# A change to a kernel

A Trainium2 kernel in raw Bass. Each change is traced through the code before it is run; then its result is given, and at the end why.

## The inputs

The reference program's inputs, by name, type and shape:

~~~text
x: float32 [128, 128, 256]
ctx_1024: float32 [128, 128, 256]
L0_attn_W_qkv: float32 [256, 768]
L0_attn_b_qkv: float32 [768]
L0_attn_W_proj: float32 [256, 256]
L0_attn_b_proj: float32 [256]
L0_xattn_Wi_w: float32 [8, 768]
L0_xattn_Wi_b: float32 [8]
L0_xattn_Wf_w: float32 [8, 768]
L0_xattn_Wf_b: float32 [8]
L0_xattn_gn_w: float32 [256]
L0_xattn_gn_b: float32 [256]
L0_ffn_W1: float32 [1024, 256]
L0_ffn_b1: float32 [1024]
L0_ffn_W2: float32 [256, 1024]
L0_ffn_b2: float32 [256]
L0_ffn_scale: float32 []
~~~

## The kernel

This version passes the check below. Parts that the changes do not touch are left out, as marked.

~~~python
from contextlib import ExitStack
import math
import numpy as np
import concourse.bass as bass
from concourse import mybir
F32 = mybir.dt.float32
BF16 = mybir.dt.bfloat16
F32R = mybir.dt.float32r
ACT = mybir.ActivationFunctionType
ALU = mybir.AluOpType
AX_X = mybir.AxisListType.X
P = 128
D = 256
S = 128
G = 4
N = G * S
KD = D // P
HID = 1024
KH = HID // P
HEADS = 8
HD = D // HEADS
R = 4
# ... lines 23 to 36 left out
    def at(self, it, k):
        return it * self.per + (self.base + k)
class Chain(Counter):
    def start(self, it):
        self.it, self.k = it, 0
    def link(self, eng, ins):
        self.k += 1
        ins.then_inc(self.h, 1)
        eng.wait_ge(self.h, self.at(self.it, self.k))
# ... lines 46 to 53 left out
def build(nc, x, ctx_in, W_qkv, b_qkv, W_proj, b_proj, Wi_w, Wi_b, Wf_w, Wf_b, gn_w, gn_b,
# ... lines 55 to 59 left out
    with ctx:
        def sb(name, shape, dt=F32):
            return ctx.enter_context(nc.sbuf_tensor(name, shape, dt))
# ... lines 63 to 65 left out
        def per_step(name, per, base=None):
            c = Counter(sem(name), per, 1 if base is None else base)
            if base is None:
                opened.append(c)
            return c
        ident = sb("ident", [P, P])
# ... lines 72 to 81 left out
        WgT = sb("WgT", [P, 4, 32])
        gbias = sb("gbias", [P, 1])
        W1h = sb("W1h", [P, KD, HID], F32R)
        W1l = sb("W1l", [P, KD, HID], F32R)
        W2f = sb("W2f", [P, KH, D])
# ... lines 87 to 94 left out
        onehot = sb("onehot", [P, HEADS, 32])
# ... lines 96 to 98 left out
        ones = sb("ones", [P, P])
        lntau = sb("lntau", [P, 1])
        xin = sb("xin", [P, G, D])
        xn1 = sb("xn1", [P, G, D])
# ... lines 103 to 109 left out
        nmx = sb("nmx", [P, G])
        psums = sb("psums", [P, G])
        rinv = sb("rinv", [P, G])
        PT = sb("PT", [P, N])
        pxT = sb("pxT", [P, KD, N])
        x2 = sb("x2", [P, G, D])
        xn2 = sb("xn2", [P, G, D])
        xn2T = sb("xn2T", [P, KD, N])
# ... lines 118 to 121 left out
        vc = sb("vc", [P, G, D])
        xg = sb("xg", [P, G, D])
        gate = sb("gate", [P, P])
        gabs = sb("gabs", [P, P])
        lsig = sb("lsig", [P, P])
        csum = sb("csum", [P, P])
# ... lines 128 to 131 left out
        parts = sb("parts", [96, 2, P], BF16)
# ... lines 133 to 140 stand in the diff
        cden = sb("cden", [P, G * HEADS])
        harg = sb("harg", [P, G * HEADS])
        hrs0 = sb("hrs0", [P, G * HEADS])
        htmp = sb("htmp", [P, G * HEADS])
# ... lines 145 to 151 stand in the diff
        Z = sb("Z", [P, KD, R, 32])
        Zo = sb("Zo", [P, KD, 32])
        E = sb("E", [P, P])
        T = sb("T", [P, 2, N])
        Ev = sb("Ev", [P, D])
        gT = sb("gT", [P, N])
        hs_all = sb("hs_all", [P, KH, N])
        ot = sb("ot", [P, G, D])
# ... lines 160 to 169 left out
        TAB = [bank("TA"), bank("TB")]
        UAB = [bank("UA"), bank("UB")]
        DD = bank("DD")
        QQ = bank("QQ")
        PV = bank("PV")
        GT = bank("GT")
# ... lines 176 to 181 stand in the diff
        wn = stage[:, 0:1536].rearrange("p (k e) -> p k e", k=KD)
# ... lines 183 to 186 left out
        wgn = xn1T[:, 0, :].rearrange("p n -> p n")
# ... lines 188 to 194 stand in the diff
        s_ident = sem("ident_made")
# ... lines 196 to 200 left out
        x_loaded = per_step("x_loaded", 16, 16)
        ctx_loaded = per_step("ctx_loaded", 16, 16)
        e_loaded = per_step("e_loaded", 16, 16)
        ev_loaded = per_step("ev_loaded", R * G * 16)
# ... lines 205 to 211 stand in the diff
        score_mm = per_step("score_mm", 1)
# ... lines 213 to 215 left out
        PT_mm = per_step("PT_mm", 1)
        px_mm = per_step("px_mm", 2)
        wv_mm = per_step("wv_mm", 2)
        em_mm = per_step("em_mm", 1)
        d_mm = per_step("d_mm", 2 * G)
        qk_mm = per_step("qk_mm", 2)
        pv_mm = per_step("pv_mm", G)
        ht_mm = per_step("ht_mm", G)
        down_mm = per_step("down_mm", G)
        gT_mm = per_step("gT_mm", 1)
# ... lines 226 to 232 stand in the diff
        sc_ok = per_step("sc_ok", 1)
        QKs_ok = per_step("QKs_ok", 8)
        h_ok = per_step("h_ok", KH)
        lnsig_ok = per_step("lnsig_ok", 1)
        probs_ok = per_step("probs_ok", 1)
        PT_ok = per_step("PT_ok", 1)
        px_ok = per_step("px_ok", 2)
        em_ok = per_step("em_ok", 1)
        dexp_ok = per_step("dexp_ok", 2 * G)
        HS_ok = per_step("HS_ok", G)
        HT_ok = per_step("HT_ok", G)
        sq_ok = per_step("sq_ok", G)
        gT_ok = per_step("gT_ok", 1)
        xf_ok = per_step("xf_ok", 1)
        hrs0_ok = per_step("hrs0_ok", 1)
# ... lines 248 to 254 stand in the diff
        xn3l_ok = per_step("xn3l_ok", 2)
        t_ok = per_step("t_ok", 2)
        y_ok = per_step("y_ok", 1)
        csum_ok = per_step("csum_ok", 1)
# ... lines 259 to 261 left out
        emT_ok = per_step("emT_ok", 1)
        zo_ok = per_step("zo_ok", 1)
        c_ok = per_step("c_ok", 2 * G)
        x2_ok = per_step("x2_ok", G)
        hred_ok = per_step("hred_ok", G)
        harg_ok = per_step("harg_ok", 1)
        x3_ok = per_step("x3_ok", 1)
        ot_ok = per_step("ot_ok", G)
        xb_ok = per_step("xb_ok", 1)
        vc_ok = per_step("vc_ok", 1)
        xg_ok = per_step("xg_ok", 1)
# ... lines 273 to 343 left out
        def _(pool):
# ... lines 345 to 378 left out
            pool.affine_select(out=v, in_=v, compare_op=ALU.not_equal, fill=1.0, base=0,
                               pattern=[[-4, 2], [-8, G], [-32, R]], channel_multiplier=1)
# ... lines 381 to 387 stand in the diff
            def step(it):
# ... lines 389 to 395 stand in the diff
                pool.wait_ge(xn_ok[1].h, xn_ok[1].at(it, 0))
                pool.wait_ge(xg_ok.h, xg_ok.at(it, 1))
                pool.tensor_tensor(x2[:, :, :], xin[:, :, :], cvp[:, :].unsqueeze(1).broadcast_to([P, G, D]),
                                   ALU.add).then_inc(xb_ok.h, 1)
                pool.wait_ge(hmean_ok.h, hmean_ok.at(it, 0))
                pool.wait_ge(pv_mm.h, pv_mm.at(it, 0))
# ... lines 402 to 411 left out
        def _(act):
            a = a_chain
            def ln_root(i, it):
                act.wait_ge(ve_ok[i].h, ve_ok[i].at(it, 1))
                a.link(act, act.activation(lv[i][:, :], ve[i][:, :], ACT.Ln))
                act.activation(rs0[i][:, :], lv[i][:, :], ACT.Exp, scale=-0.5).then_inc(rs0_ok[i].h, 1)
# ... lines 418 to 422 left out
            act.wait_ge(s_set_v, SETUP_V)
            def evac(it, mm, ok, banks, dst, free):
                for c in range(KD):
                    act.wait_ge(mm.h, mm.at(it, c + 1))
                    if c == 0:
                        for f in free:
                            act.wait_ge(f.h, f.at(it, f.per))
                    act.activation(dst[:, c, :], banks[c][:, :], ACT.Copy).then_inc(ok.h, 1)
# ... lines 431 to 437 stand in the diff
                act.wait_ge(qT_mm.h, qT_mm.at(it, m + 1))
                act.wait_ge(score_mm.h, score_mm.at(it, 1))
# ... lines 440 to 446 stand in the diff
            def step(it, last=False):
                a.start(it)
                for c in range(KD):
                    act.wait_ge(xn3T_mm.h, xn3T_mm.at(it, c + 1))
                    if c == 0:
                        act.wait_ge(down_mm.h, down_mm.at(it, 0))
# ... lines 453 to 472 stand in the diff
                    if t == 0:
                        act.wait_ge(c_ok.h, c_ok.at(it, 0))
                    for r in range(4):
                        act.activation(QKs[:, 2 * t:2 * t + 2, r::4, :],
                                       QKB[r][:, :].rearrange("p (b f i) -> p b f i", b=2, f=2), ACT.Copy)\
                            .then_inc(QKs_ok.h, 1)
                for i, hc in enumerate(ORDER):
# ... lines 480 to 483 left out
                    act.activation(hs_all[:, hc, :], UP[i % 4][:, :], ACT.Gelu, bias=b1c[:, hc:hc + 1])\
                        .then_inc(h_ok.h, 1)
# ... lines 486 to 488 left out
                def dexp(b, hf):
                    act.wait_ge(d_mm.h, d_mm.at(it, 2 * b + hf + 1))
                    act.wait_ge(c_ok.h, c_ok.at(it, max(2 * b + hf - 1, 0)))
                    act.activation(dx[hf], DB[hf][:, :], ACT.Exp)\
# ... lines 493 to 547 stand in the diff
            step(LAST, last=True)
        @block.vector
        def _(dve):
            v = v_chain
            setup = [0]
            def done(ins):
# ... lines 554 to 556 left out
            def ln_stats(i, X, link):
                for b in range(G):
                    ins = dve.bn_stats(stat[i][:, b, :], X[:, b, :])
                link(ins)
                ln_moments(i, link)
# ... lines 562 to 571 left out
            def ln_scale(i, link):
                link(dve.tensor_tensor(nt[i][:, :], rs0[i][:, :], rs0[i][:, :], ALU.mult))
                link(dve.tensor_tensor(nt[i][:, :], nt[i][:, :], ve[i][:, :], ALU.mult))
                link(dve.tensor_scalar(nt[i][:, :], nt[i][:, :], -0.5, 1.5, ALU.mult, ALU.add))
                link(dve.tensor_tensor(rs[i][:, :], nt[i][:, :], rs0[i][:, :], ALU.mult))
            def ln_apply(i, X, Xn):
                for b in range(G):
                    src, dst = X[:, b, :], Xn[:, b, :]
                    if i == 2:
                        src = src.rearrange("p (u c) -> p c u", c=CB)
                        dst = dst.rearrange("p (c u) -> p c u", c=CB)
                    ins = dve.tensor_scalar(dst, src, mean[i][:, b:b + 1], rs[i][:, b:b + 1], ALU.subtract, ALU.mult)
                ins.then_inc(xn_ok[i].h, 1)
# ... lines 585 to 644 left out
            def value_means(it, link):
                dve.wait_ge(ctx_loaded.h, ctx_loaded.at(it, 16))
                dve.wait_ge(vc_ok.h, vc_ok.at(it, 1))
                link(dve.tensor_reduce(hmean[:, :], ctxn[:, :, :].rearrange("p b (h d) -> p (b h) d", h=HEADS),
# ... lines 649 to 655 stand in the diff
                                                   rowterm[:, b:b + 1])
# ... lines 657 to 670 stand in the diff
                    ins = dve.tensor_scalar(Z[:, k, :, 0:32:4].rearrange("p r (b j) -> p r b j", j=2),
# ... lines 672 to 676 left out
                dve.tensor_copy(Zo[:, :, :].rearrange("p k (b x) -> p k b x", b=G)[:, :, :, 0:R],
                                tokens[:, :, :, 10:10 + 2 * R:2]).then_inc(zo_ok.h, 1)
                for c in range(KD):
                    dve.wait_ge(xn3h_ok.h, xn3h_ok.at(it, c + 1))
# ... lines 681 to 690 stand in the diff
                    dve.tensor_tensor(T[:, j, :].rearrange("p (b s) -> p b s", b=G),
# ... lines 692 to 697 stand in the diff
                    band_hi = v.mark(dve.tensor_scalar(band_b[:, :], sc[:, :], BANDS[3], None, ALU.is_gt))
                    dve.wait_ge(sel_mm.h, sel_mm.at(it, 1))
                    dve.tensor_copy(acs[:, :], DD[0:32, 0:2 * P]).then_inc(acs_ok.h, 1)
# ... lines 701 to 729 left out
                    dve.tensor_scalar(nmx[:, :], nmx[:, :], -1.0, None, ALU.mult).then_inc(y_ok.h, 1)
# ... lines 731 to 735 left out
                def o_out(b):
# ... lines 737 to 743 stand in the diff
                    dve.scalar_tensor_tensor(gT[:, :].rearrange("p (b s) -> p b s", b=G),
                                             GT[:, :].rearrange("p (b s) -> p b s", b=G), bias_row[:, 0:1],
                                             own_g[:, :].unsqueeze(2).broadcast_to([P, G, S]),
                                             ALU.add, ALU.mult).then_inc(gT_ok.h, 1)
# ... lines 748 to 752 left out
                def weigh_qk(b, hf):
# ... lines 754 to 761 stand in the diff
                    dve.wait_ge(HT_ok.h, HT_ok.at(it, b + 1))
# ... lines 763 to 768 left out
# ... lines 769 to 822 stand in the diff
                link(dve.tensor_scalar(hrs[:, :], hrs[:, :], -0.5, 1.5, ALU.mult, ALU.add))
# ... lines 824 to 828 left out
                dve.wait_ge(xg_ok.h, xg_ok.at(it, 1))
                dve.wait_ge(v.h, v.upto(normed))
                dve.tensor_tensor(x3[:, :, :], Ng[:, :, :], xg[:, :, :], ALU.add).then_inc(x3_ok.h, 1)
                dve.wait_ge(x3_ok.h, x3_ok.at(it, 1))
                for b in range(G):
# ... lines 834 to 843 stand in the diff
# ... lines 844 to 847 left out
        def _(pe):
            def transposes(it, src, banks, mm, waits, chunks=range(KD)):
                for w, k in waits:
                    pe.wait_ge(w.h, w.at(it, k))
                for c in chunks:
                    for b in range(G):
                        ins = pe.transpose(banks[c][:, b * S:(b + 1) * S], src[:, b, c * P:(c + 1) * P], ident[:, :])
# ... lines 855 to 866 stand in the diff
# ... lines 867 to 910 left out
            for i in range(4):
                pe.wait_ge(s_set_v, V_TAB + 6 + 2 * i if i < 2 else V_TAB + 7 + i)
                for kk in range(2):
                    for oc in range(KD):
                        src = w2p[i][:, oc * D + kk * P:oc * D + kk * P + P]
                        ins = pe.transpose(TAB[i % 2][:, kk * D + oc * P:kk * D + oc * P + P], src, ident[:, :])
# ... lines 917 to 924 stand in the diff
                    project_q(-1, m, k)
# ... lines 926 to 956 stand in the diff
                        ins = pe.matmul(GT[32 * r:32 * r + 32, :], Z[:, k, r, :], xn3T[:, k, :],
                                        start=(k == 0), stop=(k == 1))
                ins.then_inc(gram_mm.h, 1)
                def up(i):
                    hc = ORDER[i]
# ... lines 962 to 968 stand in the diff
                    for w, xt in ((W1h, xn3h), (W1l, xn3h), (W1h, xn3l)):
                        for k in range(KD):
                            if i == 0 and xt is xn3l:
                                pe.wait_ge(xn3l_ok.h, xn3l_ok.at(it, k + 1))
                            pe.matmul(UP[i % 4][:, :], w[:, k, hc * P:(hc + 1) * P], xt[:, k, :],
                                      start=(w is W1h and xt is xn3h and k == 0), stop=False)
                def up_adapter(j):
                    pe.wait_ge(t_ok.h, t_ok.at(it, j + 1))
                    if j == 0:
                        pe.wait_ge(e_loaded.h, e_loaded.at(it, 0))
# ... lines 979 to 981 left out
                def qk(t):
                    if t == 0:
                        pe.wait_ge(sc_ok.h, sc_ok.at(it, 1))
# ... lines 985 to 990 stand in the diff
                        tok = slice((2 * t + b) * S, (2 * t + b + 1) * S)
                        for f in range(2):
                            for r in range(4):
                                lane = slice(32 * r, 32 * r + 32)
                                ins = pe.matmul(QKB[r][:, (2 * b + f) * P:(2 * b + f + 1) * P],
                                                ctxT[lane, f, tok], xn2T[lane, f, tok], start=True, stop=True)
# ... lines 997 to 1002 stand in the diff
                    pe.matmul(DD[0:32, 0:P], sel_i[:, :], gate[:, :], start=True, stop=False)
                    pe.matmul(DD[0:32, 0:P], sel_nf[:, :], csum[:, :], start=False, stop=True)
                    pe.matmul(DD[0:32, P:2 * P], sel_f[:, :], csum[:, :], start=True, stop=True).then_inc(sel_mm.h, 1)
                for i in range(4, KH):
                    up(i)
                    if not last and i in (4, 6):
# ... lines 1009 to 1028 stand in the diff
                            ins = pe.matmul(GT[32 * c:32 * c + 32, :], Zo[:, k, :], hs_all[:, KD * c + k, :],
                                            start=(k == 0), stop=(k == 1))
                    ins.then_inc(gT_mm.h, 1)
                def adapt(b):
# ... lines 1033 to 1039 stand in the diff
                    for b in range(G):
# ... lines 1041 to 1043 left out
                def decay(b, hf):
                    k = 2 * b + hf
                    pe.wait_ge(dexp_ok.h, dexp_ok.at(it, max(k - 1, 0)))
                    if k == 0:
                        pe.wait_ge(QKs_ok.h, QKs_ok.at(it, 8))
                        pe.wait_ge(parts_ok.h, parts_ok.at(it, 1))
                    h0 = HEADS * b + 4 * hf
                    pe.matmul(DB[hf][:, :], parts[:, 0, :], pick[:, h0:h0 + 4].unsqueeze(2).broadcast_to([96, 4, P]),
                              start=True, stop=True)
                    pe.matmul(DB[hf][:, :], ident_h[:, :], later[:, :].unsqueeze(1).broadcast_to([P, 4, P]),
                              start=False, stop=True, skip_group_check=True)
                    for h in range(4):
                        ins = pe.matmul(DB[hf][:, h * P:(h + 1) * P], pick[:, h0 + h:h0 + h + 1].broadcast_to([96, P]), parts[:, 1, :],
# ... lines 1057 to 1133 stand in the diff
            step(LAST, last=True)
LOADS_A = 6
LOADS = 2 * KD + CB + 3
V_WT = 7 + 2 + 1
# ... lines 1138 to 1144 stand in the diff
    nc = bacc.Bacc("TRN2", target_bir_lowering=False, num_devices=1)
# ... lines 1146 to 1159 left out
~~~

## The check

Each version is built for the chip and then run in the instruction-level simulator with its race detector on. The run must end, and the outputs must be finite and agree with the reference within bounds. A version can fail by a data race, a semaphore race, a deadlock, NaN or inf, wrong values, a read of memory that it has not written, or a refusal by the build. The simulator fills memory that was never written with NaN and refuses most reads of bytes that still belong to an earlier tile.

## Change 1, to the kernel above

~~~diff
--- before.py
+++ after.py
@@ -133,8 +133,8 @@
         em = sb("em", [P, P])
         emT = sb("emT", [P, 32])
         dx = [qT[:, i, :] for i in range(2)]
-        C = sb("C", [P, HEADS, P])
-        HS = sb("HS", [P, 3 * P])
+        C = sb("C", [P, 2, HEADS, P])
+        HS = sb("HS", [P, 2, 3 * P])
         HT = sb("HT", [P, 2, 3 * P])
         sq = sb("sq", [P, D])
         v32 = sb("v32", [P, G * HEADS])
@@ -145,7 +145,7 @@
         hrs = sb("hrs", [P, G * HEADS])
         Ng = sb("Ng", [P, G, D])
         x3 = xg
-        xn3 = xn2
+        xn3 = sb("xn3", [P, G, D])
         xn3T = sb("xn3T", [P, KD, N])
         xn3h = sb("xn3h", [P, KD, N], F32R)
         xn3l = sb("xn3l", [P, KD, N], F32R)
@@ -176,6 +176,8 @@
         UP = UAB + [PV, TAB[1]]
         QKB = [TAB[0], QQ, GT, DD]
         DB = [DD, QQ]
+        PB = [PV, UAB[1]]
+        OB = [UAB[0], UAB[0], UAB[1], UAB[0]]
         w1n = [xn3T[:, :, :].rearrange("p a b -> p (a b)").rearrange("p (q d) -> p q d", q=4), vc[:, :, :]]
         w2n = [t[:, :, :].rearrange("p a b -> p (a b)") for t in (ctxT, qT)]
         stage = QKs[:, :, :, :].rearrange("p a b c -> p (a b c)")
@@ -188,7 +190,7 @@
         wg3 = xn2T[:, :, :].rearrange("p a b -> p (a b)")[0:16, 0:3 * D]
         bp_b = sc[:, 0:D]
         w1p = [t[:, 2 * j:2 * j + 2, :].rearrange("p a b -> p (a b)") for t in (Ng, ot) for j in range(2)]
-        w2p = [C[:, 4 * j:4 * j + 4, :].rearrange("p a b -> p (a b)") for j in range(2)] + [pxT[:, j, :] for j in range(2)]
+        w2p = [C[:, 0, 4 * j:4 * j + 4, :].rearrange("p a b -> p (a b)") for j in range(2)] + [pxT[:, j, :] for j in range(2)]
         s_load_a = sem("attention_weights_loaded")
         s_load = sem("other_weights_loaded")
         s_gbias = sem("gate_biases_loaded")
@@ -205,7 +207,7 @@
         stored = per_step("stored", 16)
         xn1T_mm = per_step("xn1T_mm", 2, 2)
         ctxT_mm = per_step("ctxT_mm", 2, 2)
-        xn2T_mm = per_step("xn2T_mm", 2, 2)
+        xn2T_mm = per_step("xn2T_mm", 2)
         qT_mm = per_step("qT_mm", 2, 2)
         gate_mm = per_step("gate_mm", 1)
         xn3T_mm = per_step("xn3T_mm", 2)
@@ -226,7 +228,7 @@
         adapt_mm = per_step("adapt_mm", G)
         xn1T_ok = per_step("xn1T_ok", 2, 2)
         ctxT_ok = per_step("ctxT_ok", 2, 2)
-        xn2T_ok = per_step("xn2T_ok", 2, 2)
+        xn2T_ok = per_step("xn2T_ok", 2)
         qT_ok = per_step("qT_ok", 2, 2)
         xn3T_ok = per_step("xn3T_ok", 2)
         xn3h_ok = per_step("xn3h_ok", 2)
@@ -248,7 +250,7 @@
         rs0_ok = [per_step("rs0_ok0", 1, 1), per_step("rs0_ok1", 1), per_step("rs0_ok2", 1)]
         ve_ok = [per_step("ve_ok0", 1, 1), per_step("ve_ok1", 1), per_step("ve_ok2", 1)]
         xn_ok = [per_step("xn1_ok", 1, 1), per_step("xn2_ok", 1), per_step("xn3_ok", 1)]
-        rowterm_ok = per_step("rowterm_ok", 1, 1)
+        rowterm_ok = per_step("rowterm_ok", 1)
         hmean_ok = per_step("hmean_ok", 1, 1)
         gate_ok = per_step("gate_ok", 1)
         z_ok = per_step("z_ok", 1)
@@ -381,7 +383,7 @@
             v = sel_g[:, :, :].rearrange("p b (c r) -> p b c r", c=CB)
             pool.affine_select(out=v, in_=v, compare_op=ALU.not_equal, fill=1.0, base=0,
                                pattern=[[-8, G], [-32, CB], [-1, R]], channel_multiplier=1)
-            for t in (WgT, x2, xn2, x3, Z, Zo, E, Ev, em):
+            for t in (WgT, x2, xn2, xn3, x3, Z, Zo, E, Ev, em):
                 pool.memset(t[tuple([slice(None)] * len(t.shape))], 0.0)
             pool.memset(gbias[:, :], 0.0).then_inc(s_zero, 1)
             pool.wait_ge(s_set_v, SETUP_V)
@@ -389,7 +391,7 @@
                 pool.wait_ge(x2_ok.h, x2_ok.at(it, 0))
                 pool.wait_ge(xn_ok[2].h, xn_ok[2].at(it, 0))
                 pool.wait_ge(xf_ok.h, xf_ok.at(it, 1))
-                pool.wait_ge(t_ok.h, t_ok.at(it, 2))
+                pool.wait_ge(xn3l_ok.h, xn3l_ok.at(it, 2))
                 pool.tensor_tensor(xg[:, :, :], x2[:, :, :], gnb_b[:, :].unsqueeze(1).broadcast_to([P, G, D]),
                                    ALU.add).then_inc(xg_ok.h, 1)
                 pool.wait_ge(x_loaded.h, x_loaded.at(it, 0))
@@ -431,7 +433,12 @@
             def evac_xn1T(it):
                 evac(it, xn1T_mm, xn1T_ok, TAB, xn1T, [score_mm])
             def evac_xn2T(it):
-                evac(it, xn2T_mm, xn2T_ok, TAB, xn2T, [gate_mm, qk_mm])
+                for c in range(KD):
+                    act.wait_ge(xn2T_mm.h, xn2T_mm.at(it, c + 1))
+                    if c == 0:
+                        act.wait_ge(gate_mm.h, gate_mm.at(it, 0))
+                        act.wait_ge(qk_mm.h, qk_mm.at(it, 0))
+                    act.activation(xn2T[:, c, :], DB[1 - c][:, :], ACT.Copy).then_inc(xn2T_ok.h, 1)
             def evac_ctxT(it):
                 evac(it, ctxT_mm, ctxT_ok, [QQ, DD], ctxT, [qk_mm])
             def evac_qT(it, m):
@@ -440,7 +447,6 @@
                 act.wait_ge(c_ok.h, c_ok.at(it, 2 * G))
                 act.activation(qT[:, m, :], TAB[m][:, :], ACT.Identity, bias=cq[:, m:m + 1]).then_inc(qT_ok.h, 1)
             evac_xn1T(-1)
-            evac_xn2T(-1)
             evac_ctxT(-1)
             evac_qT(-1, 0)
             evac_qT(-1, 1)
@@ -453,20 +459,21 @@
                     act.activation(xn3T[:, c, :], (QQ, DD)[c][:, :], ACT.Copy).then_inc(xn3T_ok.h, 1)
                 for c in range(KD):
                     act.activation(xn3h[:, c, :], (QQ, DD)[c][:, :], ACT.Copy).then_inc(xn3h_ok.h, 1)
+                act.wait_ge(x3_ok.h, x3_ok.at(it, 0))
+                act.wait_ge(stored.h, stored.at(it, 0))
+                act.activation(ot[:, :, :], x3[:, :, :], ACT.Copy).then_inc(xf_ok.h, 1)
                 if not last:
                     act.wait_ge(score_mm.h, score_mm.at(it, 1))
-                    act.wait_ge(rowterm_ok.h, rowterm_ok.at(it, 0))
+                    act.wait_ge(rowterm_ok.h, rowterm_ok.at(it, 1))
                     for b in range(G):
                         ins = act.activation(sc[:, b * S:(b + 1) * S], TAB[0][:, b * S:(b + 1) * S], ACT.Identity,
                                              bias=rowterm[:, b:b + 1], scale=SCALE)
                     ins.then_inc(sc_ok.h, 1)
+                    evac_xn2T(it)
                     act.wait_ge(gate_ok.h, gate_ok.at(it, 1))
                     a.link(act, act.activation(gabs[:, :], gate[:, :], ACT.Abs))
                     a.link(act, act.activation(lsig[:, :], gabs[:, :], ACT.Exp, scale=-1.0))
                     act.activation(gabs[:, :], lsig[:, :], ACT.Ln, bias=1.0).then_inc(lnsig_ok.h, 1)
-                act.wait_ge(x3_ok.h, x3_ok.at(it, 0))
-                act.wait_ge(stored.h, stored.at(it, 0))
-                act.activation(ot[:, :, :], x3[:, :, :], ACT.Copy).then_inc(xf_ok.h, 1)
                 act.preload_act_table(ACT.Gelu)
                 def keep_qk(t):
                     act.wait_ge(qk_mm.h, qk_mm.at(it, t + 1))
@@ -493,55 +500,61 @@
                         .then_inc(dexp_ok.h, 1)
                 def hs(b):
                     act.wait_ge(pv_mm.h, pv_mm.at(it, b + 1))
-                    act.activation(HS[:, :], PV[:, 0:3 * P], ACT.Copy).then_inc(HS_ok.h, 1)
+                    act.wait_ge(ht_mm.h, ht_mm.at(it, max(b - 1, 0)))
+                    act.activation(HS[:, b % 2, :], PB[b % 2][:, 0:3 * P], ACT.Copy).then_inc(HS_ok.h, 1)
                 def ht(b):
                     act.wait_ge(ht_mm.h, ht_mm.at(it, b + 1))
                     if b >= 2:
                         act.wait_ge(ng_ok.h, ng_ok.at(it, b - 1))
                         act.wait_ge(hred_ok.h, hred_ok.at(it, b - 1))
-                    act.activation(HT[:, b % 2, :], PV[:, 0:3 * P], ACT.Copy).then_inc(HT_ok.h, 1)
+                    act.activation(HT[:, b % 2, :], PB[b % 2][:, 0:3 * P], ACT.Copy).then_inc(HT_ok.h, 1)
                     act.wait_ge(HT_ok.h, HT_ok.at(it, b + 1))
                     act.wait_ge(hred_ok.h, hred_ok.at(it, b))
                     act.activation(sq[:, :], HT[:, b % 2, 0:D], ACT.Square).then_inc(sq_ok.h, 1)
-                act.wait_ge(y_ok.h, y_ok.at(it, 1))
-                for b in range(G):
-                    ins = act.activation(y[:, b * S:(b + 1) * S], y[:, b * S:(b + 1) * S], ACT.Exp,
-                                         bias=nmx[:, b:b + 1], accum_out=psums[:, b:b + 1])
-                ins.then_inc(probs_ok.h, 1)
-                dexp(0, 0)
+                def exps():
+                    act.wait_ge(y_ok.h, y_ok.at(it, 1))
+                    for b in range(G):
+                        ins = act.activation(y[:, b * S:(b + 1) * S], y[:, b * S:(b + 1) * S], ACT.Exp,
+                                             bias=nmx[:, b:b + 1], accum_out=psums[:, b:b + 1])
+                    ins.then_inc(probs_ok.h, 1)
+                def px_copy(m):
+                    act.wait_ge(px_mm.h, px_mm.at(it, m + 1))
+                    act.activation(pxT[:, m, :], TAB[m][:, :], ACT.Copy).then_inc(px_ok.h, 1)
+                def PT_copy():
+                    act.wait_ge(PT_mm.h, PT_mm.at(it, 1))
+                    act.activation(PT[:, :], TAB[1][:, :], ACT.Copy).then_inc(PT_ok.h, 1)
                 act.wait_ge(md_ok.h, md_ok.at(it, 1))
                 act.activation(em[0:32, :], em[0:32, :], ACT.Exp, scale=-1.0, bias=lntau[0:32, :]).then_inc(em_ok.h, 1)
+                dexp(0, 0)
                 dexp(0, 1)
-                act.wait_ge(PT_mm.h, PT_mm.at(it, 1))
-                act.activation(PT[:, :], TAB[1][:, :], ACT.Copy).then_inc(PT_ok.h, 1)
-                for m in range(KD):
-                    act.wait_ge(px_mm.h, px_mm.at(it, m + 1))
-                    act.activation(pxT[:, m, :], TAB[m][:, :], ACT.Copy).then_inc(px_ok.h, 1)
                 ln_root(0, it)
+                exps()
                 dexp(1, 0)
                 hs(0)
+                dexp(1, 1)
                 ht(0)
-                dexp(1, 1)
+                PT_copy()
                 dexp(2, 0)
-                ln_root(1, it)
                 hs(1)
                 dexp(2, 1)
+                px_copy(0)
                 ht(1)
+                px_copy(1)
                 dexp(3, 0)
                 hs(2)
+                dexp(3, 1)
                 ht(2)
-                dexp(3, 1)
-                evac_xn1T(it)
                 hs(3)
                 ht(3)
-                evac_xn2T(it)
                 act.wait_ge(harg_ok.h, harg_ok.at(it, 1))
                 a.link(act, act.activation(htmp[:, :], harg[:, :], ACT.Ln))
                 act.activation(hrs0[:, :], htmp[:, :], ACT.Exp, scale=-0.5).then_inc(hrs0_ok.h, 1)
+                evac_xn1T(it)
                 evac_ctxT(it)
+                ln_root(2, it)
                 evac_qT(it, 0)
-                ln_root(2, it)
                 evac_qT(it, 1)
+                ln_root(1, it)
                 a.end()
             with act.Fori(0, LAST) as it:
                 step(it)
@@ -649,7 +662,6 @@
                                        AX_X, ALU.add))
                 dve.tensor_scalar(hmean[:, :], hmean[:, :], 1.0 / HD, None, ALU.mult).then_inc(hmean_ok.h, 1)
             def row_terms(it, link):
-                dve.wait_ge(sc_ok.h, sc_ok.at(it, 1))
                 for b in range(G):
                     product = (sc, band_a)[b // 2][:, (b % 2) * D:(b % 2) * D + D]
                     ins = dve.tensor_tensor_reduce(product, xn1[:, b, :], wrow[:, :], 1.0, 0.0, ALU.mult, ALU.add,
@@ -657,14 +669,10 @@
                 link(ins)
                 dve.tensor_scalar(rowterm[:, :], rowterm[:, :], c0[:, 0:1], None, ALU.add).then_inc(rowterm_ok.h, 1)
             value_means(-1, done)
-            row_terms(-1, done)
             assert setup[0] == SETUP_V, setup[0]
             def step(it, last=False):
                 v.start(it)
                 link = lambda ins: v.link(dve, ins)
-                if not last:
-                    dve.wait_ge(gate_mm.h, gate_mm.at(it, 1))
-                    dve.tensor_scalar(gate[:, :], GT[:, 0:P], gbias[:, 0:1], None, ALU.add).then_inc(gate_ok.h, 1)
                 dve.wait_ge(xn3T_ok.h, xn3T_ok.at(it, 2))
                 tokens = xn3T[:, :, :].rearrange("p k (b s) -> p k b s", b=G)
                 for k in range(KD):
@@ -681,10 +689,7 @@
                     dve.tensor_tensor(xn3l[:, c, :], xn3T[:, c, :], xn3h[:, c, :].bitcast(F32), ALU.subtract)\
                        .then_inc(xn3l_ok.h, 1)
                 if not last:
-                    dve.wait_ge(lnsig_ok.h, lnsig_ok.at(it, 1))
-                    link(dve.scalar_tensor_tensor(lsig[:, :], gate[:, :], 0.0, gabs[:, :], ALU.min, ALU.subtract))
-                    dve.tensor_tensor_scan(csum[:, :], ones[:, :], lsig[:, :], 0.0, ALU.mult, ALU.add)\
-                       .then_inc(csum_ok.h, 1)
+                    row_terms(it, link)
                 dve.wait_ge(gram_mm.h, gram_mm.at(it, 1))
                 dve.wait_ge(up_mm.h, up_mm.at(it, 0))
                 for j in range(2):
@@ -692,6 +697,14 @@
                                       GT[:, :].rearrange("p (b s) -> p b s", b=G),
                                       own_t[:, G * j:G * j + G].unsqueeze(2).broadcast_to([P, G, S]),
                                       ALU.mult).then_inc(t_ok.h, 1)
+                if not last:
+                    dve.wait_ge(gate_mm.h, gate_mm.at(it, 1))
+                    dve.tensor_scalar(gate[:, :], GT[:, 0:P], gbias[:, 0:1], None, ALU.add).then_inc(gate_ok.h, 1)
+                if not last:
+                    dve.wait_ge(lnsig_ok.h, lnsig_ok.at(it, 1))
+                    link(dve.scalar_tensor_tensor(lsig[:, :], gate[:, :], 0.0, gabs[:, :], ALU.min, ALU.subtract))
+                    dve.tensor_tensor_scan(csum[:, :], ones[:, :], lsig[:, :], 0.0, ALU.mult, ALU.add)\
+                       .then_inc(csum_ok.h, 1)
                 if not last:
                     dve.wait_ge(sc_ok.h, sc_ok.at(it, 1))
                     band_lo = v.mark(dve.tensor_scalar(band_a[:, :], sc[:, :], BANDS[0], 0.3, ALU.is_ge, ALU.mult))
@@ -737,7 +750,7 @@
                     dve.wait_ge(adapt_mm.h, adapt_mm.at(it, b + 1))
                     if b == 0:
                         dve.wait_ge(xf_ok.h, xf_ok.at(it, 1))
-                    dve.tensor_tensor(ot[:, b, :], UAB[b % 2][:, 0:D], ot[:, b, :], ALU.add).then_inc(ot_ok.h, 1)
+                    dve.tensor_tensor(ot[:, b, :], OB[b][:, 0:D], ot[:, b, :], ALU.add).then_inc(ot_ok.h, 1)
                 def gT_copy():
                     dve.wait_ge(gT_mm.h, gT_mm.at(it, 1))
                     dve.wait_ge(adapt_mm.h, adapt_mm.at(it, 0))
@@ -754,8 +767,8 @@
                     k = 2 * b + hf
                     dve.wait_ge(dexp_ok.h, dexp_ok.at(it, k + 1))
                     dve.wait_ge(QKs_ok.h, QKs_ok.at(it, 4 * (b // 2) + 4))
-                    dve.wait_ge(pv_mm.h, pv_mm.at(it, b))
-                    dve.tensor_tensor(C[:, 4 * hf:4 * hf + 4, :].rearrange("p h i -> p (h i)"), dx[hf],
+                    dve.wait_ge(pv_mm.h, pv_mm.at(it, max(b - 1, 0)))
+                    dve.tensor_tensor(C[:, b % 2, 4 * hf:4 * hf + 4, :].rearrange("p h i -> p (h i)"), dx[hf],
                                       QKs[:, b, 4 * hf:4 * hf + 4, :].rearrange("p h i -> p (h i)"), ALU.mult)\
                         .then_inc(c_ok.h, 1)
                 def head_sums(b):
@@ -769,54 +782,49 @@
                     dve.wait_ge(sq_ok.h, sq_ok.at(it, b + 1))
                     dve.tensor_reduce(v32[:, 8 * b:8 * b + 8], sq[:, :].rearrange("p (h d) -> p h d", h=HEADS),
                                       AX_X, ALU.add).then_inc(hred_ok.h, 1)
+                def add_x2(b):
+                    dve.wait_ge(wv_mm.h, wv_mm.at(it, b // 2 + 1))
+                    if b == 0:
+                        dve.wait_ge(xb_ok.h, xb_ok.at(it, 1))
+                    dve.scalar_tensor_tensor(x2[:, b, :], TAB[b // 2][:, (b % 2) * D:(b % 2) * D + D],
+                                             rinv[:, b:b + 1], x2[:, b, :], ALU.mult, ALU.add).then_inc(x2_ok.h, 1)
+                def apply0():
+                    dve.wait_ge(score_mm.h, score_mm.at(it, 1))
+                    dve.wait_ge(px_mm.h, px_mm.at(it, 2))
+                    ln_apply(0, xin, xn1)
+                dve.wait_ge(x_loaded.h, x_loaded.at(it, 16))
+                ln_stats(0, xin, link)
+                value_means(it, link)
                 weigh_qk(0, 0)
-                dve.wait_ge(probs_ok.h, probs_ok.at(it, 1))
-                link(dve.reciprocal(rinv[:, :], psums[:, :]))
-                gT_copy()
                 weigh_qk(0, 1)
                 dve.wait_ge(em_mm.h, em_mm.at(it, 1))
                 dve.tensor_copy(emT[:, :], GT[:, 0:32]).then_inc(emT_ok.h, 1)
-                dve.wait_ge(emT_ok.h, emT_ok.at(it, 1))
-                dve.wait_ge(x_loaded.h, x_loaded.at(it, 16))
-                ln_stats(0, xin, link)
-                o_out(0)
                 dve.wait_ge(rs0_ok[0].h, rs0_ok[0].at(it, 1))
                 ln_scale(0, link)
-                dve.wait_ge(score_mm.h, score_mm.at(it, 1))
-                dve.wait_ge(px_mm.h, px_mm.at(it, 2))
-                ln_apply(0, xin, xn1)
                 weigh_qk(1, 0)
-                dve.wait_ge(xb_ok.h, xb_ok.at(it, 1))
-                dve.wait_ge(xg_ok.h, xg_ok.at(it, 1))
-                for b in range(G):
-                    dve.wait_ge(wv_mm.h, wv_mm.at(it, b // 2 + 1))
-                    ins = dve.scalar_tensor_tensor(x2[:, b, :], TAB[b // 2][:, (b % 2) * D:(b % 2) * D + D],
-                                                   rinv[:, b:b + 1], x2[:, b, :], ALU.mult, ALU.add)
-                    ins.then_inc(x2_ok.h, 1)
+                gT_copy()
+                weigh_qk(1, 1)
                 head_sums(0)
-                weigh_qk(1, 1)
-                dve.wait_ge(x2_ok.h, x2_ok.at(it, G))
-                ln_stats(1, x2, link)
                 weigh_qk(2, 0)
-                value_means(it, link)
                 weigh_qk(2, 1)
+                o_out(0)
                 head_sums(1)
-                o_out(1)
-                row_terms(it, link)
+                dve.wait_ge(probs_ok.h, probs_ok.at(it, 1))
+                link(dve.reciprocal(rinv[:, :], psums[:, :]))
                 weigh_qk(3, 0)
-                dve.wait_ge(rs0_ok[1].h, rs0_ok[1].at(it, 1))
-                ln_scale(1, link)
                 weigh_qk(3, 1)
-                dve.wait_ge(e_loaded.h, e_loaded.at(it, 0))
-                dve.wait_ge(ev_loaded.h, ev_loaded.at(it, R * G * 16))
-                ln_apply(1, x2, xn2)
+                apply0()
                 head_sums(2)
+                add_x2(0)
+                add_x2(1)
                 head_sums(3)
                 dve.wait_ge(hred_ok.h, hred_ok.at(it, G))
                 link(dve.tensor_scalar(cden[:, :], cden[:, :], TAU * 1e-6, CLAMP, ALU.add, ALU.min))
                 link(dve.scalar_tensor_tensor(cden[:, :], cden[:, :], EPS, cden[:, :], ALU.mult, ALU.mult))
                 dve.scalar_tensor_tensor(harg[:, :], v32[:, :], 1.0 / HD, cden[:, :], ALU.mult, ALU.add)\
                    .then_inc(harg_ok.h, 1)
+                add_x2(2)
+                add_x2(3)
                 dve.wait_ge(hrs0_ok.h, hrs0_ok.at(it, 1))
                 link(dve.tensor_tensor(hrs[:, :], hrs0[:, :], hrs0[:, :], ALU.mult))
                 link(dve.tensor_tensor(hrs[:, :], hrs[:, :], harg[:, :], ALU.mult))
@@ -834,10 +842,19 @@
                     ins = dve.bn_stats(stat[2][:, b, :], x3[:, b, :])
                 link(ins)
                 ln_moments(2, link)
+                o_out(1)
                 dve.wait_ge(rs0_ok[2].h, rs0_ok[2].at(it, 1))
                 ln_scale(2, link)
+                dve.wait_ge(xn3T_mm.h, xn3T_mm.at(it, 2))
+                dve.wait_ge(e_loaded.h, e_loaded.at(it, 0))
+                dve.wait_ge(ev_loaded.h, ev_loaded.at(it, R * G * 16))
+                ln_apply(2, x3, xn3)
+                dve.wait_ge(x2_ok.h, x2_ok.at(it, G))
+                ln_stats(1, x2, link)
+                dve.wait_ge(rs0_ok[1].h, rs0_ok[1].at(it, 1))
+                ln_scale(1, link)
                 dve.wait_ge(xn2T_mm.h, xn2T_mm.at(it, 2))
-                ln_apply(2, x3, xn3)
+                ln_apply(1, x2, xn2)
                 o_out(2)
                 o_out(3)
                 v.end()
@@ -855,12 +872,12 @@
                     ins.then_inc(mm.h, 1)
             def turn_xn1(it):
                 transposes(it, xn1, TAB, xn1T_mm, [(xn_ok[0], 1), (x2_ok, G)])
-            def turn_xn2(it, c):
-                transposes(it, xn2, TAB, xn2T_mm, [(xn_ok[1], 1), (xn1T_ok, 2)], [c])
+            def turn_xn2(it):
+                transposes(it, xn2, [QQ, DD], xn2T_mm, [(xn_ok[1], 0), (xn3h_ok, 2)])
             def turn_ctx(it):
                 transposes(it, ctxn, [QQ, DD], ctxT_mm, [(ctx_loaded, 16), (dexp_ok, 2 * G), (c_ok, 2 * G)])
             def project_q(it, m, k):
-                pe.wait_ge(xn2T_ok.h, xn2T_ok.at(it, m + 1))
+                pe.wait_ge(xn1T_ok.h, xn1T_ok.at(it, 2))
                 ins = pe.matmul(TAB[m][:, :], A_w[:, k, m * P:(m + 1) * P], xn1T[:, k, :],
                                 start=(k == 0), stop=(k == 1))
                 if k == 1:
@@ -917,8 +934,6 @@
                 ins.then_inc(s_set_pe, 1)
             pe.wait_ge(s_set_v, SETUP_V)
             turn_xn1(-1)
-            turn_xn2(-1, 0)
-            turn_xn2(-1, 1)
             turn_ctx(-1)
             for m in range(KD):
                 for k in range(KD):
@@ -926,31 +941,27 @@
             def step(it, last=False):
                 pe.wait_ge(emT_ok.h, emT_ok.at(it, 0))
                 pe.wait_ge(gT_ok.h, gT_ok.at(it, 0))
-                pe.wait_ge(xn2T_ok.h, xn2T_ok.at(it, 0))
                 pe.wait_ge(ctxT_ok.h, ctxT_ok.at(it, 0))
-                if not last:
+                pe.wait_ge(qT_ok.h, qT_ok.at(it, 0))
+                def gates():
+                    pe.wait_ge(xn2T_ok.h, xn2T_ok.at(it, 2))
+                    pe.wait_ge(t_ok.h, t_ok.at(it, 2))
                     for k in range(4):
                         src = xn2T if k < 2 else ctxT
                         for b in range(G):
                             ins = pe.matmul(GT[32 * b:32 * b + 32, 0:S], WgT[:, k, :], src[:, k % 2, b * S:(b + 1) * S],
                                             start=(k == 0), stop=(k == 3))
                     ins.then_inc(gate_mm.h, 1)
-                pe.wait_ge(qT_ok.h, qT_ok.at(it, 0))
                 def score(b):
                     for k in range(KD):
                         ins = pe.matmul(TAB[0][:, b * S:(b + 1) * S], qT[:, k, b * S:(b + 1) * S],
                                         xn1T[:, k, b * S:(b + 1) * S], start=(k == 0), stop=(k == 1))
                     return ins
-                if not last:
-                    for b in range(1):
-                        score(b)
                 transposes(it, xn3, [QQ, DD], xn3T_mm, [(xn_ok[2], 0)])
                 if not last:
-                    for b in range(1, G):
+                    for b in range(G):
                         ins = score(b)
                     ins.then_inc(score_mm.h, 1)
-                if not last:
-                    pe.wait_ge(gate_ok.h, gate_ok.at(it, 1))
                 pe.wait_ge(z_ok.h, z_ok.at(it, 1))
                 for k in range(KD):
                     for r in range(R):
@@ -962,7 +973,7 @@
                     if i == 0:
                         pe.wait_ge(ot_ok.h, ot_ok.at(it, 0))
                         pe.wait_ge(xn3h_ok.h, xn3h_ok.at(it, 2))
-                    elif i == 2:
+                    elif i == 1:
                         pe.wait_ge(HT_ok.h, HT_ok.at(it, 0))
                     elif i >= 4:
                         pe.wait_ge(h_ok.h, h_ok.at(it, i - 3))
@@ -985,6 +996,7 @@
                         pe.wait_ge(xn3h_ok.h, xn3h_ok.at(it, 2))
                         pe.wait_ge(t_ok.h, t_ok.at(it, 2))
                         pe.wait_ge(acs_ok.h, acs_ok.at(it, 1))
+                        pe.wait_ge(gate_ok.h, gate_ok.at(it, 1))
                     else:
                         pe.wait_ge(QKs_ok.h, QKs_ok.at(it, 4))
                     for b in range(2):
@@ -997,6 +1009,10 @@
                     ins.then_inc(qk_mm.h, 1)
                 for i in range(4):
                     up(i)
+                    if i == 0 and not last:
+                        turn_xn2(it)
+                    elif i == 1 and not last:
+                        gates()
                 up_adapter(0)
                 if not last:
                     pe.wait_ge(csum_ok.h, csum_ok.at(it, 1))
@@ -1009,20 +1025,22 @@
                         qk(i // 2 - 2)
                 up_adapter(1)
                 def down(b):
-                    if b >= 2:
-                        pe.wait_ge(ot_ok.h, ot_ok.at(it, b - 1))
+                    if b == 1 or b == 3:
+                        pe.wait_ge(ot_ok.h, ot_ok.at(it, (b + 1) // 2))
+                    elif b == 2 and not last:
+                        pe.wait_ge(HT_ok.h, HT_ok.at(it, G))
                     for i, k in enumerate(ORDER):
                         if b == 0 and i >= 4:
                             pe.wait_ge(h_ok.h, h_ok.at(it, i + 1))
                         elif b == 0 and i == 0:
                             pe.wait_ge(h_ok.h, h_ok.at(it, 5))
-                        ins = pe.matmul(UAB[b % 2][:, 0:D], hs_all[:, k, b * S:(b + 1) * S], W2f[:, k, :],
+                        ins = pe.matmul(OB[b][:, 0:D], hs_all[:, k, b * S:(b + 1) * S], W2f[:, k, :],
                                         start=(i == 0), stop=(i == KH - 1))
                     ins.then_inc(down_mm.h, 1)
                 def low_rank():
                     pe.wait_ge(zo_ok.h, zo_ok.at(it, 1))
                     if not last:
-                        pe.wait_ge(QKs_ok.h, QKs_ok.at(it, 8))
+                        pe.wait_ge(emT_ok.h, emT_ok.at(it, 1))
                     pe.wait_ge(h_ok.h, h_ok.at(it, KH))
                     for k in range(KD):
                         for c in range(CB):
@@ -1033,7 +1051,7 @@
                     if b == 0:
                         pe.wait_ge(gT_ok.h, gT_ok.at(it, 1))
                         pe.wait_ge(ev_loaded.h, ev_loaded.at(it, R * G * 16))
-                    pe.matmul(UAB[b % 2][:, 0:D], gT[:, b * S:(b + 1) * S], Ev[:, :], start=False, stop=True,
+                    pe.matmul(OB[b][:, 0:D], gT[:, b * S:(b + 1) * S], Ev[:, :], start=False, stop=True,
                               skip_group_check=True).then_inc(adapt_mm.h, 1)
                 if last:
                     low_rank()
@@ -1057,77 +1075,87 @@
                                         start=False, stop=True, skip_group_check=True)
                     ins.then_inc(d_mm.h, 1)
                 def pv(b):
-                    pe.wait_ge(HT_ok.h, HT_ok.at(it, b))
+                    pe.wait_ge(HT_ok.h, HT_ok.at(it, max(b - 1, 0)))
                     pe.wait_ge(c_ok.h, c_ok.at(it, 2 * b + 2))
                     if b == 0:
                         pe.wait_ge(vc_ok.h, vc_ok.at(it, 1))
+                    elif b == 1:
+                        pe.wait_ge(h_ok.h, h_ok.at(it, 6))
+                    bank = PB[b % 2]
                     for h in range(HEADS):
                         q = 32 * (h % 4)
-                        pe.matmul(PV[q:q + 32, 2 * P:3 * P], onehot[:, h, :], C[:, h, :],
+                        pe.matmul(bank[q:q + 32, 2 * P:3 * P], onehot[:, h, :], C[:, b % 2, h, :],
                                   start=(h < 4), stop=(h >= 4))
                     for h in range(HEADS):
                         q = 32 * (h % 4)
-                        ins = pe.matmul(PV[q:q + 32, (h // 4) * P:(h // 4 + 1) * P], vc[:, b, HD * h:HD * h + HD],
-                                        C[:, h, :], start=True, stop=True)
+                        ins = pe.matmul(bank[q:q + 32, (h // 4) * P:(h // 4 + 1) * P], vc[:, b, HD * h:HD * h + HD],
+                                        C[:, b % 2, h, :], start=True, stop=True)
                     ins.then_inc(pv_mm.h, 1)
                 def turn_h(b):
                     pe.wait_ge(HS_ok.h, HS_ok.at(it, b + 1))
                     for k in range(3):
-                        ins = pe.transpose(PV[:, k * P:(k + 1) * P], HS[:, k * P:(k + 1) * P], ident[:, :])
+                        ins = pe.transpose(PB[b % 2][:, k * P:(k + 1) * P], HS[:, b % 2, k * P:(k + 1) * P], ident[:, :])
                     ins.then_inc(ht_mm.h, 1)
-                decay(0, 0)
-                decay(0, 1)
-                down(0)
-                low_rank()
-                pe.wait_ge(probs_ok.h, probs_ok.at(it, 1))
-                for b in range(G):
-                    ins = pe.transpose(TAB[1][:, b * S:(b + 1) * S], y[:, b * S:(b + 1) * S], ident[:, :])
-                ins.then_inc(PT_mm.h, 1)
-                decay(1, 0)
-                pe.wait_ge(PT_ok.h, PT_ok.at(it, 1))
-                pe.wait_ge(sc_ok.h, sc_ok.at(it, 1))
-                for m in range(KD):
+                def turn_em():
+                    pe.wait_ge(em_ok.h, em_ok.at(it, 1))
+                    pe.wait_ge(QKs_ok.h, QKs_ok.at(it, 8))
+                    pe.transpose(GT[:, 0:P], em[:, :], ident[:, :]).then_inc(em_mm.h, 1)
+                def turn_probs():
+                    pe.wait_ge(probs_ok.h, probs_ok.at(it, 1))
+                    for b in range(G):
+                        ins = pe.transpose(TAB[1][:, b * S:(b + 1) * S], y[:, b * S:(b + 1) * S], ident[:, :])
+                    ins.then_inc(PT_mm.h, 1)
+                def mix(m):
+                    pe.wait_ge(PT_ok.h, PT_ok.at(it, 1))
                     for b in range(G):
                         ins = pe.matmul(TAB[m][:, b * S:(b + 1) * S], xn1[:, b, m * P:(m + 1) * P],
                                         PT[:, b * S:(b + 1) * S], start=True, stop=True)
                     ins.then_inc(px_mm.h, 1)
-                pe.wait_ge(em_ok.h, em_ok.at(it, 1))
-                pe.wait_ge(gT_ok.h, gT_ok.at(it, 1))
-                pe.transpose(GT[:, 0:P], em[:, :], ident[:, :]).then_inc(em_mm.h, 1)
-                adapt(0)
-                pv(0)
-                decay(1, 1)
-                down(1)
-                pe.wait_ge(px_ok.h, px_ok.at(it, 2))
-                for b in range(G):
+                def values(b):
+                    pe.wait_ge(px_ok.h, px_ok.at(it, 2))
                     for k in range(KD):
                         ins = pe.matmul(TAB[b // 2][:, (b % 2) * D:(b % 2) * D + D], pxT[:, k, b * S:(b + 1) * S],
                                         Wvp[:, k, :], start=(k == 0), stop=(k == 1))
                     if b % 2 == 1:
                         ins.then_inc(wv_mm.h, 1)
+                decay(0, 0)
+                decay(0, 1)
+                down(0)
+                turn_em()
+                decay(1, 0)
+                low_rank()
+                pv(0)
+                decay(1, 1)
+                turn_probs()
                 turn_h(0)
                 decay(2, 0)
-                adapt(1)
+                adapt(0)
                 pv(1)
                 decay(2, 1)
+                mix(0)
+                turn_h(1)
+                mix(1)
                 decay(3, 0)
-                turn_h(1)
                 pv(2)
                 decay(3, 1)
+                values(0)
                 turn_h(2)
+                values(1)
+                pv(3)
+                values(2)
+                values(3)
+                turn_h(3)
+                down(1)
+                adapt(1)
                 turn_xn1(it)
-                pv(3)
-                turn_xn2(it, 0)
-                turn_h(3)
-                turn_xn2(it, 1)
+                turn_ctx(it)
                 down(2)
-                turn_ctx(it)
+                adapt(2)
                 project_q(it, 0, 0)
                 project_q(it, 0, 1)
-                adapt(2)
-                down(3)
                 project_q(it, 1, 0)
                 project_q(it, 1, 1)
+                down(3)
                 adapt(3)
             with pe.Fori(0, LAST) as it:
                 step(it)
@@ -1138,7 +1166,7 @@
 V_BIAS = V_WT + 2 + 2 + 2 + 4
 V_W1 = V_BIAS + 4
 V_TAB = V_W1 + 8 + 1 + 2 + 3
-SETUP_V = V_TAB + 8 + 4 + 2
+SETUP_V = V_TAB + 8 + 4 + 1
 def kernel(**inputs):
     import concourse.bacc as bacc
     from concourse.bass_utils import run_bass_kernel_spmd
~~~

### Trace

**Step 1, the diff.**
- `C` gains a leading 2 and `HS` gains a 2. `xn3` leaves `xn2` for its own buffer. `PB=[PV,UB]`, `OB=[UA,UA,UB,UA]`. `w2p` indexes `C[:,0]`.
- `xn2T_mm`, `xn2T_ok` and `rowterm_ok` lose their setup base. Pool zeroes `xn3`, and its xg wait moves from `t_ok` to `xn3l_ok`.
- ACT: `evac_xn2T` moves to the step start and reads QQ, DD. The copy to `ot` comes earlier. hs/ht use `PB`, and the middle and tail are reordered.
- DVE: `row_terms` is early and gate work comes after T. `add_x2`, `apply0` and LN 1/LN 2 are reordered.
- PE: `turn_xn2` and `gates` sit inside the up loop. em, probs, mix, values and down are reordered. `SETUP_V` drops by 1.

**Step 2, setup and counters.** `row_terms(-1, done)` called `link` once, so 1 fewer matches `+ 1`. With base None, `at(0,0)=1`. `at(it,c+1)` in `evac_xn2T` counts two per step, matching the two chunk increments of `turn_xn2`. `xn2_ok` already had base None, so `(xn_ok[1], 0)` asks for 1 at trip 0, over zeroed `xn2`. `xn3` is new: is it written before trip 0 reads it? Pool's tuple now holds it, before the `s_zero` increment that covered `xn2`. The DVE wait on `s_zero` is among the lines left out.

**Step 3, space.** Growth is C 4096, HS 1536 and xn3 4096 bytes per partition, 9.5 KiB. The total cannot be formed. The large printed buffers come to roughly 165 KiB, so about 208 KiB usable is not obviously threatened.

**Step 4, step head.** PE waits `ctxT_ok`, `qT_ok`, `gT_ok`, `emT_ok` at 0, which frees QQ/DD, TA/TB and GT. It transposes xn3 into QQ/DD, writes all four scores into TA, then gram into GT.
ACT copies xn3T and xn3h, then `ot`, then needs `rowterm_ok(it,1)`. Can DVE supply it? `row_terms` follows xn3l, which needs only `xn3h_ok`: yes.
Its products land in `sc`. ACT's previous write was met by DVE's previous `sc_ok` wait, and ACT's next write follows `rowterm_ok`. `rowterm` is rewritten next trip, after DVE's `sc_ok(it,1)`. `xn1` was written last trip with several chain links between.

**Step 5, turn_xn2 and gates.** `turn_xn2` writes QQ, DD after `(xn3h_ok, 2)`, ACT's final read there. ACT reads `DB[1-c]`: QQ for 0, DD for 1, matching. The xn2T overwrite waits for last trip's `gate_mm` and `qk_mm`.
Does `gates()` hang after up(1)? It needs `xn2T_ok` 2, coming from ACT after sc, and `t_ok` 2, coming from DVE after gram. Neither needs `gate_mm`. DVE waits for `gate_mm` only after T, and ACT waits for `gate_ok` only after xn2T. No cycle. GT passes from T to gates by `t_ok`, and to `qk(0)` by the added `gate_ok` wait. The sel matmul writes DD after PE has seen `xn2T_ok` 2.

**Step 6, the four UP banks.** up(0) on UA waits all previous `ot_ok`, covering UA and UB. up(1) on UB now needs HT readers of `PB[1]`, and waits `HT_ok(it,0)`, covering PV for up(2) too. up(3) on TB follows `qT_ok`.

**Step 7, the attention pipeline by hand.** ACT reaches em exp, dexp00, dexp01, root0, exps and dexp10. PE does decay00, decay01, down(0), turn_em, decay10, low_rank. GT goes QKs 8 → em → `emT_ok` → low_rank. DVE now waits for x and ctx before weigh00. Pool can issue xb and vc from `xf_ok`, `xn3l_ok` and the previous `pv_mm`, so those loads have no printed dependence on weigh00; the DMA lines are left out.
b=0: pv(0) needs c 2; hs(0); decay11 needs dexp 3; turn_probs needs probs, issued by ACT before dexp10; turn_h(0).
b=1: pv(1) on UB waits `h_ok` 6. Index 5 is the last gelu on UB, and that is count 6. hs(1), decay21 (dexp 5), mix(0) to TA, turn_h(1), mix(1).
ACT takes px_copy(0) before ht(1), and PE issues mix(0) before turn_h(1): same order. b=2: pv(2) wants HT 1, c 6.
b=3: pv(3) wants HT 2, c 8. DVE reaches weigh31 after head_sums(1) and probs, before any wv wait. No cycle.

**Step 8, double buffers.** C: weigh(b) waits `pv_mm` b-1, so pv(b-2) is complete. HS: hs(b) waits `ht_mm` b-1, so turn_h(b-2) has read it. PB: pv(b) waits `HT_ok` b-1, so copy b-2 is done. b=0 and 1 rest on the previous step's finished counts. All three are exact.

**Step 9, UA and UB for down.** The `adapt` matmul has start=False, so nothing else may start a group in its bank first. down(0) to adapt(0) on UA: only pv(0) and turn_h(0) on PV, decay on DD/QQ, and TB/GT writes intervene. The Trainium skill's PSUM page makes `first_mm` clear only the bank × quadrants it writes, so UA keeps its bits. down(1) waits `ot_ok` 1; down(2) on UB waits `HT_ok` 4; down(3) on UA waits `ot_ok` 2. DVE's o_out(1) precedes its wait for `rs0_ok[2]`, so down(3) is served.
Last step: the loop body is left out; low_rank has waited `h_ok` 8, freeing UB for down(2). If each adapt follows its down, ot counts 1 and 2 arrive.

**Step 10, TAB.** mix(0) writes TA after QKs; mix(1) writes TB after `PT_ok`; values waits `px_ok` 2. add_x2(0,1) reads TA while PE writes TB, different banks. turn_xn1 waits `x2_ok` 4. project_q waits `xn1T_ok` 2, so both evacuations are done before either bank is written.

**Step 11, tail.** ACT: hrs0, xn1T, ctxT, root2, qT0, qT1, root1. DVE: harg, add_x2(2,3), x3, o_out(1), xn3, stats1, xn2. root1 comes after qT1, whose PE work does not need LN 1. xn3's overwrite waits `xn3T_mm`, which is added, and `e_loaded` and `ev_loaded`, the moved waits. x2's overwrite by Pool still waits `xn_ok[1].at(it,0)`. Is the dropped `xg_ok` wait before the x2 add a hole? Pool waits `xg_ok` before xb, and DVE waits `xb_ok`: closed. Chain link counts per step are the same on ACT and DVE.

**Step 12, weighing.** No printed line yields a fault. The riskiest new access is pv(1) writing UB between gelu and down(2). It is closed by `h_ok` 6 before and `HT_ok(it, G)` after, with `HT_ok(it,0)` before the next up(1). What remains uncertain is the hidden DMA order and the space total. The forecast is a pass.

Verdict before the run: it passes the check (chance of passing: 77 in 100).

### Result

The version passed the check. It also gave the right result on a Trainium2 chip.

## Why change 1 passed

A near version failed with a data race:

~~~text
PsumBankConflict: PSUM bank conflict (core 0): DVE READ(GT) and the earlier PE WRITE(GT) both use PSUM bank 7, partitions 0-31, and nothing orders them: the earlier instruction is PE instruction #257 and engine DVE is only synchronized with PE instructions through #246.
Prior Instruction I-1705 :  PE Matmult out=[dt.float32@GT_set:[[512, 32], [1, 512]]] in=[dt.float32@hs_all_set+512:[[4096, 128], [1, 512]], dt.float32@Zo_set+32:[[64, 128], [1, 32]]] start_tensor_calc=False stop_tensor_calc=True tile_size=(128, 32) tile_position=(0, 0) 
[cut]
~~~

From that version to this one (the hunks that bear on the fault; 7 others are left out):

~~~diff
--- before.py
+++ after.py
@@ -1042,5 +1041,5 @@
                     pe.wait_ge(zo_ok.h, zo_ok.at(it, 1))
                     if not last:
-                        pe.wait_ge(QKs_ok.h, QKs_ok.at(it, 8))
+                        pe.wait_ge(emT_ok.h, emT_ok.at(it, 1))
                     pe.wait_ge(h_ok.h, h_ok.at(it, KH))
                     for k in range(KD):
~~~

The easiest place to break is bank GT, because the change reverses two of its users. In the passing kernel `low_rank()` came first and the `em` transpose waited on `gT_ok.at(it, 1)`. Now `turn_em()` comes first, DVE reads the result with `dve.tensor_copy(emT[:, :], GT[:, 0:32])`, and `low_rank()` then overwrites GT.

`pe.wait_ge(emT_ok.h, emT_ok.at(it, 1))` in `low_rank()` holds those writes until that copy is done. This follows from the code.

The near version kept `pe.wait_ge(QKs_ok.h, QKs_ok.at(it, 8))` there. That count covers ACT's reads of GT but not the `emT` copy, and `turn_em()` already waits for it. Its message names a DVE read of GT against PE instruction #257, a matmul of `Zo` with `hs_all` on partitions 0-31, which is the `c == 0`, `stop` matmul of `low_rank()`. DVE was synchronized only through #246. The DVE instruction is not printed; it is likely the `emT` copy, which waits only for `em_mm`. The rule comes from the message and agrees with the Trainium skill's PSUM page: two engines on one bank and quadrant must be ordered.

The seven other hunks between the two versions are not printed, so what they touch cannot be read here. The other handoffs hold by counts: C, HS and `PB` by waits that cover index `b - 2` within the step, UB by `h_ok` 6 and `HT_ok` `G`.

The trace in hindsight. The forecast was right. Step 7 decided it with "QKs 8 → em → `emT_ok` → low_rank", although step 12 named UB as the riskiest place.
- Step 7 is false in "decay11 needs dexp 3" and "decay21 (dexp 5)": `max(k - 1, 0)` gives 2 for k=3 and 4 for k=5.
- Step 4 is false in "Its products land in `sc`": `(sc, band_a)[b // 2]` puts b=2 and b=3 in `band_a`.
- Step 3 is false in "large printed buffers come to roughly 165 KiB": the printed `sb` declarations come to about 128 KiB; others are left out.

The pass settles the doubts about space and, for the simulator's detector, the hidden DMA order. Steps 2, 3, 7 and 9 rested partly on left-out lines.

To carry over. When a change reverses two users of one PSUM bank, list the readers of the user that now comes first, and check that what the later writer waits for covers all of them, not just that it keeps the wait it carried in the old order.
